# A change to a kernel

A Trainium2 kernel in raw Bass. Each change is traced through the code before it is run; then its result is given, and at the end why.

## The inputs

The reference program's inputs, by name, type and shape:

~~~text
x: float32 [12500, 96]
src: int32 [412500]
dst: int32 [412500]
edge_attr_4: float32 [412500, 4]
edge_weight1: float32 [412500, 1]
L0_gnn_W_l0: float32 [1, 96]
L0_gnn_b_l0: float32 [96]
L0_gnn_W_l1: float32 [96, 96]
L0_gnn_b_l1: float32 [96]
L0_gnn_W00: float32 [96, 96]
L0_gnn_b00: float32 [96]
L0_gnn_W01: float32 [96, 96]
L0_gnn_b01: float32 [96]
L0_gnn_W10: float32 [96, 96]
L0_gnn_b10: float32 [96]
L0_gnn_W11: float32 [96, 96]
L0_gnn_b11: float32 [96]
L1_gnn_W_node: float32 [96, 96]
L1_gnn_b_node: float32 [96]
L1_gnn_g_node: float32 [96]
L1_gnn_beta_node: float32 [96]
L1_gnn_W_edge: float32 [4, 96]
L1_gnn_b_edge: float32 [96]
L1_gnn_g_edge: float32 [96]
L1_gnn_beta_edge: float32 [96]
L1_gnn_W_msg: float32 [288, 96]
L1_gnn_b_msg: float32 [96]
L1_gnn_g_msg: float32 [96]
L1_gnn_beta_msg: float32 [96]
~~~

## The kernel

This version passes the check below. Parts that the changes do not touch are left out, as marked.

~~~python
from contextlib import ExitStack
import concourse.bass as bass
from concourse import mybir
F32 = mybir.dt.float32
BF16 = mybir.dt.bfloat16
I32 = mybir.dt.int32
ALU = mybir.AluOpType
ACT = mybir.ActivationFunctionType
AX_X = mybir.AxisListType.X
P = 128
T = 26
W = 112
R = 32
CH = 4
CHUNKS = [(t, min(CH, T - t)) for t in range(0, T, CH)]
NC_ = len(CHUNKS)
# ... lines 17 to 22 stand in the diff
UN = 10
EPS = 1e-5
def slabs_of(edges):
    return -(-edges // (T * P * V)) * V
def inner_steps(n, npad, slabs):
    halves, step = slabs // U, NODE_TILES * P
    steps = min((n * (halves - 1) // halves - P) // step, npad // step, halves - 1)
    return max(steps // (V // U) * (V // U), 0)
GROUPS = [(0, (NC_ + 1) // 2 - 1), ((NC_ + 1) // 2, NC_ - 1)]
# ... lines 32 to 34 left out
def need(eng, sem, count):
    if not isinstance(count, int) or count > 0:
        eng.wait_ge(sem, count)
# ... lines 38 to 57 left out
def staged(eng, iters, width, plan, ahead=None, start=None, side=()):
    parts = V // U
    half = width // parts
    def beside(k, late, q):
        h, at = q // half, q % half
        for place, stage in side:
            if late > 0 and place == at:
                stage((k - start) * parts + h)
            if (late > 1 or (late and h)) and place == at + half:
                stage((k - start) * parts + h - 1)
    def body(k, late):
        if ahead:
            ahead(k)
        for q in range(width):
            beside(k, late, q)
            for lag, stage in plan:
                if q >= lag:
                    stage(k, q - lag)
                elif not opening(k):
                    stage(k - 1, q - lag + width)
    phases(eng, iters, iters if start is None else start, body)
    for place, stage in side:
        if place >= half and start < iters:
            stage((iters - start) * parts - 1)
    for q in range(max(lag for lag, _ in plan)):
        for lag, stage in plan:
            if q < lag:
                stage(iters - 1, width + q - lag)
def chunk(q):
    t0, nt = CHUNKS[q % NC_]
    return q // NC_, q % NC_, t0, nt
def gnn_kernel(nc, a, out):
    NPAD, C = a["x_rows"].shape
    N = a["nodes"]
    E = a["edges"]
    S = slabs_of(E)
    ITERS = S // V
    STEP = NODE_TILES * P
    STEPS = NPAD // STEP
    TILES = NPAD // P
    EPAD = S * T * P
    C1 = C + 1
# ... lines 100 to 104 left out
    PAIRS = V // U
    FIRST = ITERS - inner_steps(N, NPAD, S) // PAIRS
    PIECE = COLS // ITERS
    assert STEPS % UN == 0 and COLS % ITERS == 0 and S <= P and N < NPAD and C + R <= P
    ctx = ExitStack()
    with ctx:
        def sb(name, shape, dt=F32, where=ctx):
            return where.enter_context(nc.sbuf_tensor(name, shape, dt))
        stage = [0]
        def pools(where, **banks):
            stage[0] += 1
            return {n: [where.enter_context(nc.psum_tensor(f"ps{stage[0]}_{n}{i}", [P, 512], F32)) for i in range(k)]
                    for n, k in banks.items()}
        class Sems(dict):
# ... lines 119 to 121 left out
            def __missing__(self, n):
                self[n] = nc.alloc_semaphore(f"{self.block}_{n}")
# ... lines 124 to 127 left out
        sums = sb("sums", [C1, NPAD])
        rel = sb("rel", [P, S * T])
# ... lines 130 to 133 left out
        ident = sb("ident", [P, P])
# ... lines 135 to 142 left out
        w_e0 = sb("w_e0", [C1, C])
        w_e1 = sb("w_e1", [C, C])
        w_conv = [[sb(f"w_conv{l}_{i}", [C1, C]) for i in range(2)] for l in range(2)]
        b_conv = [[sb(f"b_conv{l}_{i}", [C, 1]) for i in range(2)] for l in range(2)]
        w_wide = sb("w_wide", [C1, 3 * C])
# ... lines 148 to 158 left out
        sumsq = sb("sumsq", [P, CH * C])
# ... lines 160 to 169 left out
        near = nc.dram_tensor("near", (S, T * P), BF16, kind="Internal").ap()
# ... lines 171 to 179 left out
        def split(go, done, v, x, parts):
            for i, part in enumerate(parts):
                go(v.tensor_copy(part, x))
                done()
                if i < 2:
                    go(v.tensor_tensor(x, x, part, ALU.subtract))
                    done()
        with ExitStack() as st:
            dst_i = sb("dst_i", [P, S * T], I32, st)
            dst_n = sb("dst_n", [S, T * P], I32, st)
            near_f = sb("near_f", [S, T * P], F32, st)
            near_b = sb("near_b", [S, T * P], BF16, st)
            inside = sb("inside", [P, T * P], F32, st)
# ... lines 193 to 201 left out
            loads = [(ident, a["ident"]), (node_row, a["node_row"]), (first, a["first"]), (is_node, a["is_node"]),
# ... lines 203 to 206 left out
            for l in range(2):
                for i in range(2):
                    loads += [(w_conv[l][i], a[f"w_conv{l}_{i}"]), (b_conv[l][i], a[f"b_conv{l}_{i}"])]
            block = st.enter_context(nc.Block())
            @block.sync
            def _(sp):
# ... lines 213 to 224 left out
            def _(act):
# ... lines 226 to 229 left out
            def _(pe):
# ... lines 231 to 235 left out
            def _(v):
# ... lines 237 to 242 left out
                go(v.tensor_scalar(base_f[:], heads[:].rearrange("p (s c) -> p s c", c=NC_)[:, :, 0],
                                   float(N - W), 0.0, ALU.min, ALU.max))
# ... lines 245 to 259 left out
                rel3 = rel[:].rearrange("p (s t) -> p s t", t=T)
                go(v.tensor_tensor(rel3, rel3, base_all[:].unsqueeze(2).to_broadcast([P, S, T]), ALU.subtract))
                done()
                seen = inside[:, 0:S * T]
                go(v.tensor_scalar(seen, rel[:], 0.0, None, ALU.is_ge))
                done()
                go(v.scalar_tensor_tensor(out=seen, in0=rel[:], scalar=float(W), in1=seen,
                                          op0=ALU.is_lt, op1=ALU.mult, accum_out=tmp[:, 0:1]))
                v.wait_ge(s["near"], 16)
                for c, (t0, nt) in enumerate(CHUNKS):
                    go(v.tensor_scalar(near_f[:, t0 * P:(t0 + nt) * P], dst_n[:, t0 * P:(t0 + nt) * P],
# ... lines 271 to 280 left out
                go(v.tensor_scalar(tmp[0:1, 2:3], ps["count"][0][0:1, 0:1], ps["count"][0][0:1, 1:2], float(2 * E),
                                   ALU.add, ALU.is_equal))
# ... lines 283 to 286 left out
                done()
        def edge_pass(name, table, y=None, split_edges=False, stats=False, last=False):
            K = KE + 1 if last else KW
            HC = C + R if last else C
            M = C1 if last else C
            with ExitStack() as st:
                idx = [sb(f"{name}_idx{j}", [P, T], I32, st) for j in range(V)]
                got = [sb(f"{name}_got{j}", [P, T * C], F32, st) for j in range(V)]
                AT = 64 if stats else 0
# ... lines 296 to 304 stand in the diff
                if last:
                    w_q = [sb(f"{name}_w_q{r}", [P, NC_ * C], F32, st) for r in range(U)]
                    sq = [sb(f"{name}_sq{i}", [P, CH * C], F32, st) for i in range(2)]
                    spread = sb("spread", [C, P], F32, st)
                    slab_sq = sb("slab_sq", [C, S], F32, st)
                    tot = sb("tot", [P, 2 * C], F32, st)
                    mom = sb("mom", [P, 2 * C], F32, st)
                    var = sb("var", [P, C], F32, st)
                    nf_in = sb("nf_in", [P, NODE_TILES * C], F32, st)
                    q_idx = sb(f"{name}_q_idx", [P, T], I32, st)
                if stats:
                    srow = [row[r][0:KE, :] for r in range(U)]
                    feat = [sb(f"{name}_feat{i}", [C, CH * P], F32, st) for i in range(2)]
                    parts = sb(f"{name}_parts", [C, NC_ * 6], F32, st)
                    mv1 = sb(f"{name}_mv1", [C, 2], F32, st)
                    xs = sb("xs", [P, NODE_TILES * C], F32, st)
                    xt = sb("xt", [C1, STEP], F32, st)
# ... lines 322 to 330 left out
                if not last:
                    z = sb(f"{name}_z", [C1, STEP], F32, st)
                if split_edges:
# ... lines 334 to 337 left out
                    e_f = sb(f"{name}_e_f", [P, D * PIECE], F32, st)
                    e_p = sb(f"{name}_e_p", [P, 3 * D * PIECE], BF16, st)
                    hid_f = [sb(f"hid_f{i}", [k, C], F32, st) for i, k in enumerate((KW, KE))]
                    pick = [sb(f"pick{i}", [k, 3], F32, st) for i, k in enumerate((KW, KE))]
                    hid_p = [sb(f"hid_p{i}", [KE, C], BF16, st) for i in range(3)]
                    hid_t = sb("hid_t", [KE, C], F32, st)
                    tail_f = sb("tail_f", [KE + 1, R], F32, st)
                    hid_loads = [(hid_f[0], a["w_hid0"]), (hid_f[1], a["w_hid1"]), (pick[0], a["pick0"]),
                                 (pick[1], a["pick1"]), (tail_f, a["tail"])]
# ... lines 347 to 352 stand in the diff
                    return Q * k + q - 1
                def turn(k, j):
                    return PAIRS * k + j // U
                def load_rows(sp, r, slab):
                    src, n = (ea_parts, 3 * D + 1) if last else (w_parts, 4)
                    at = bass.ds(slab * (T * P), T * P)
                    for i in range(3):
                        sp.dma_start(row[r][AT + i * n:AT + (i + 1) * n, :], src[:, at]).then_inc(s[f"row{r}"], 16)
                    if last:
                        sp.dma_start(row[r][KE:KE + 1, :], near[bass.ds(slab, 1), :]).then_inc(s[f"row{r}"], 16)
                    if stats:
                        for i in range(3):
                            n = 3 * D + 1
                            sp.dma_start(srow[r][i * n:(i + 1) * n, :], ea_parts[:, at]).then_inc(s[f"srow{r}"], 16)
# ... lines 367 to 370 left out
                def hidden(pe, r, q, n):
                    t0, nt = CHUNKS[q % NC_]
                    need(pe, s["rhid"], n)
                    if last:
                        need(pe, s["hot_t"], n)
                    pe.matmul(ps["hid"][0][0:HC, 0:nt * P], w_hid[:], row[r][AT:AT + K, t0 * P:(t0 + nt) * P],
                              start=True, stop=True).then_inc(s["hid"], 1)
                def features(pe, r, q, b, n, free):
                    t0, nt = CHUNKS[q % NC_]
                    need(pe, s["rf"], n)
                    pe.matmul(ps["feat"][0][0:C, 0:nt * P], w_hid1[0:KE, 0:C], srow[r][:, t0 * P:(t0 + nt) * P],
                              start=True, stop=True).then_inc(s["f"], 1)
                def relu_hidden(act, q, b, n, free):
                    nt = CHUNKS[q % NC_][1]
                    act.wait_ge(s["hid"], n + 1)
                    need(act, s["pre"], free)
                    act.activation(hid[b][0:C, 0:nt * P], ps["hid"][0][0:C, 0:nt * P], ACT.Relu).then_inc(s["rhid"], 1)
                def relu_features(act, q, b, n, free):
                    nt = CHUNKS[q % NC_][1]
                    act.wait_ge(s["f"], n + 1)
                    need(act, s["bn"], free)
# ... lines 392 to 397 stand in the diff
                    act.wait_ge(s["add"], n + 1)
                    if last:
# ... lines 400 to 426 stand in the diff
                    nt = CHUNKS[q % NC_][1]
                    act.wait_ge(s["msg"], n + 1)
                    need(act, s["sumsq"], sq_free)
                    act.activation(tiles_of(sq[b], nt, C), tiles_of(msg[b], nt, C), ACT.Square).then_inc(s["sq"], 1)
                def batch_statistics(v, slab, q, b, n):
                    nt = CHUNKS[q % NC_][1]
                    c = q % NC_
                    v.wait_ge(s["rf"], n + 1)
                    if c == 0:
                        need(v, s["flush"], slab)
                    v.bn_stats(parts[:, c * 6:(c + 1) * 6], feat[b][:, 0:nt * P]).then_inc(s["bn"], 1)
                    if c == NC_ - 1:
                        v.wait_ge(s["bn"], n + 1)
                        need(v, s["keep"], slab)
                        v.nop(nofuse=True)
                        v.bn_aggr(mv1[:], parts[:]).then_inc(s["flush"], 1)
                        v.wait_ge(s["flush"], slab + 1)
                        v.tensor_copy(slab_mv[:, bass.ds(slab * 2, 2)], mv1[:]).then_inc(s["keep"], 1)
                def add_gathered(v, j, q, b, n):
                    t0, nt = CHUNKS[q % NC_]
                    v.wait_ge(s["pre"], n + 1)
                    at = ps["pre"][b][:, 0:nt * C]
                    v.tensor_tensor(at, at, got[j][:, t0 * C:(t0 + nt) * C], ALU.add).then_inc(s["add"], 1)
                def add_squares(v, q, b, n):
                    nt = CHUNKS[q % NC_][1]
                    v.wait_ge(s["sq"], n + 1)
                    need(v, s["sumsq"], n)
                    v.tensor_tensor(squares[:, 0:nt * C], squares[:, 0:nt * C], sq[b][:, 0:nt * C], ALU.add).then_inc(s["sumsq"], 1)
                def prepare(v):
# ... lines 456 to 465 stand in the diff
                        go(v.memset(xt[C:C1, :], 1.0))
                        go(v.memset(none[:], -3e38))
                        go(v.memset(zeros[:], 0.0))
                        for x in acc:
                            go(v.memset(x[:], 0.0))
                        done()
                    if last:
                        fold_edges(v)
                        norm_nodes(v)
                        v.memset(squares, 0.0)
                        for r in range(U):
                            v.tensor_copy(w_q[r][0:C, :].rearrange("p (k c) -> p k c", c=C),
                                          w_e1[:].unsqueeze(1).to_broadcast([C, NC_, C]))
                    if split_edges:
# ... lines 480 to 483 left out
                        go(v.memset(sums[C:C1, :], 0.0))
                        v.wait_ge(s["hf"], 16 * len(hid_loads))
                        for x, m, to in ((hid_f[0], pick[0], w_hid0[:]), (hid_f[1], pick[1], w_hid1[0:KE, 0:C])):
# ... lines 487 to 490 left out
                            go(v.scalar_tensor_tensor(out=hid_t[0:K, :], in0=hid_p[1][0:K, :], scalar=m[:, 1:2],
                                                      in1=hid_t[0:K, :], op0=ALU.mult, op1=ALU.add))
                            done()
                            go(v.scalar_tensor_tensor(out=to, in0=hid_p[2][0:K, :], scalar=m[:, 2:3], in1=hid_t[0:K, :],
                                                      op0=ALU.mult, op1=ALU.add))
# ... lines 496 to 500 left out
                def fold_edges(v):
                    go, done = chain(v, s["fold"])
# ... lines 503 to 505 left out
                    go(v.tensor_tensor(slab_sq[:], slab_sq[:], mv3[:, 1, :], ALU.add))
                    done()
                    go(v.tensor_reduce(tmp[0:C, 8:9], mv3[:, 0, :], AX_X, ALU.add))
                    go(v.tensor_reduce(tmp[0:C, 9:10], slab_sq[:], AX_X, ALU.add))
                    done()
                    go(v.tensor_scalar(tmp[0:C, 8:10], tmp[0:C, 8:10], float(T * P) / E, None, ALU.mult))
                    done()
                    fold(v, go, done, s["f_in"], s["f_out"], tmp[0:C, 8:9], tmp[0:C, 9:10], gb_edge)
                    go(v.tensor_copy(spread[:], lift[:, C:C1].to_broadcast([C, P])))
# ... lines 515 to 520 left out
                def norm_nodes(v):
                    go, done = chain(v, s["norm"])
                    for i in range(2):
                        go(v.tensor_tensor(tot[:, i * C:(i + 1) * C], acc[i][:, 0:C], acc[i][:, C:2 * C], ALU.add))
# ... lines 525 to 543 left out
                START = max(1, ITERS - STEPS // PAIRS) if last else FIRST
# ... lines 545 to 569 left out
                def turn_cols(i):
                    on_act.wait(nc.tensor, "sums", i)
                    for t in range(NODE_TILES):
                        mm = nc.tensor.transpose(ps["node"][0][:, t * C:(t + 1) * C], cols[:, t * P:(t + 1) * P], ident[0:C, 0:C])
                    on_pe.of(mm)
                def second_rows(i):
                    on_act.wait(nc.tensor, "z", i)
                    for t in range(NODE_TILES):
                        mm = nc.tensor.matmul(ps["node"][0][:, t * C:(t + 1) * C], z[:, t * P:(t + 1) * P], w_conv[l][1][:],
                                              start=True, stop=True)
                    on_pe.of(mm)
                def turn_x2(i):
                    on_dve.wait(nc.tensor, "x1", i)
                    for t in range(NODE_TILES):
                        mm = nc.tensor.transpose(ps["node"][0][0:C, t * P:(t + 1) * P], xs[:, t * C:(t + 1) * C], ident[:])
                    on_pe.of(mm)
                def message_products(i):
                    on_act.wait(nc.tensor, "xt", i)
                    for t in range(NODE_TILES):
                        mm = nc.tensor.matmul(ps["node"][0][:, t * 2 * C:(t + 1) * 2 * C], xt[:, t * P:(t + 1) * P],
                                              w_wide[:, 0:2 * C], start=True, stop=True)
                    on_pe.of(mm)
                def node_products(i):
                    on_act.wait(nc.tensor, "pq", i)
                    for t in range(NODE_TILES):
                        mm = nc.tensor.matmul(ps["node"][0][:, t * C:(t + 1) * C], xt[:, t * P:(t + 1) * P],
                                              w_wide[:, 2 * C:3 * C], start=True, stop=True)
                    on_pe.of(mm)
                def relu_z(i):
                    on_pe.wait(nc.scalar, "a", i)
                    on_act.of(nc.scalar.activation(z[0:C, :], ps["node"][0][0:C, 0:STEP], ACT.Relu, bias=b_conv[l][0][:]))
                def clear_sums(i):
                    on_act.of(nc.scalar.copy(sums[0:C, node_cols(i)], zeros[:]))
                def relu_cols(i):
                    on_pe.wait(nc.scalar, "b", i)
                    for to in (cols[:], sums[0:C, node_cols(i)]):
                        on_act.of(nc.scalar.activation(to, ps["node"][0][0:C, 0:STEP], ACT.Relu, bias=b_conv[l][1][:]))
# ... lines 607 to 613 left out
                def copy_x2(i):
                    on_dve.wait(nc.scalar, "x1", i)
                    on_act.of(nc.scalar.copy(node_y(i), xs[:]))
                    on_pe.wait(nc.scalar, "turn", i)
                    on_act.of(nc.scalar.copy(xt[0:C, :], ps["node"][0][0:C, 0:STEP]))
                def store_pq(i):
                    on_pe.wait(nc.scalar, "pq", i)
                    on_act.of(nc.scalar.copy(rows_out[:].rearrange("p h (t c) -> p t h c", c=C),
# ... lines 622 to 634 left out
                def residual(i):
# ... lines 636 to 638 left out
                    on_dve.of(v.scalar_tensor_tensor(out=node_y(i), in0=ps["node"][0][:, 0:NODE_TILES * C], scalar=0.0,
                                                     in1=node_y(i), op0=ALU.max, op1=ALU.add))
# ... lines 641 to 647 left out
                def layer_norm(i):
# ... lines 649 to 655 left out
                    for t in range(NODE_TILES):
                        on_dve.of(v.tensor_scalar(xs[:, t * C:(t + 1) * C], y[:, bass.ds((i * NODE_TILES + t) * C, C)],
                                                  rstd[:, t:t + 1], shift[:, t:t + 1], ALU.mult, ALU.add))
# ... lines 659 to 664 left out
                def add_nf(i):
                    v = nc.vector
                    on_dve.wait(v, "nf1", i)
                    on_dve.of(v.tensor_tensor(acc[0][:], acc[0][:], nf[:], ALU.add))
                    on_act.wait(v, "sq", i)
                    on_dve.of(v.tensor_tensor(acc[1][:], acc[1][:], nf_sq[:], ALU.add))
# ... lines 671 to 675 left out
                def add_features(i):
                    v = nc.vector
                    v.wait_ge(s["n_in"], 16 * (i + 1))
                    at = nf_in[:].rearrange("p (t c) -> p t c", c=C)
                    on_dve.of(v.tensor_tensor(at, at, node_g[:].unsqueeze(1).to_broadcast([P, NODE_TILES, C]), ALU.mult))
                    on_dve.wait(v, "scaled", i)
                    on_dve.of(v.tensor_tensor(node_y(i), node_y(i), nf_in[:], ALU.add))
# ... lines 683 to 694 left out
                def node_steps(eng, lo, summed):
# ... lines 696 to 708 left out
                    if stages and lo < STEPS:
                        with eng.Fori(lo, STEPS) as i:
                            for _, stage in stages:
                                stage(i)
                def sync_windows(sp):
                    def free(sem, k, j):
                        if not opening(k) or j >= U:
                            sp.wait_ge(s[sem], Q * k + NC_ * (j - U + 1))
                            sp.nop(nofuse=True)
                    def slab_idx(k, j):
                        if not opening(k):
                            for g in range(len(GROUPS)):
                                t0, t1 = group_tiles(g)
                                sp.wait_ge(s[f"got{j}{g}"], 16 * (t1 - t0) * k)
                                sp.nop(nofuse=True)
                        load_idx(sp, j, k * V + j)
                    def next_idx(k, j, final):
                        if j + LEAD < V:
                            if not opening(k):
                                slab_idx(k, j + LEAD)
                        elif not final:
                            slab_idx(k + 1, j + LEAD - V)
                    def slab_rows(k, j):
                        r = j % U
                        free("hid", k, j)
                        if stats:
                            free("f", k, j)
                        load_rows(sp, r, k * V + j)
                        if last:
                            free("pre", k, j)
                            for c in range(NC_):
                                h = sp.value_load(head_i[0:1, bass.ds((k * V + j) * NC_ + c, 1)], min_val=0, max_val=N - R)
                                sp.dma_start(w_q[r][C:C + R, c * C:(c + 1) * C], q_rows[bass.ds(h, R), :]).then_inc(s[f"q{r}"], 16)
                    def body(k, late, final=False):
                        if opening(k):
                            for j in range(V):
# ... lines 745 to 749 left out
                        for j in range(V):
                            if late and last and j % U == 0:
                                load_features(sp, (k - START) * PAIRS + j // U)
# ... lines 753 to 756 left out
                    phases(sp, ITERS - 1, START, body)
                    body(ITERS - 1, 2, final=True)
                    if split_edges:
# ... lines 760 to 762 left out
                        sp.wait_ge(s["eout"], 48 * ITERS)
# ... lines 764 to 776 left out
                def split_piece(v, k):
                    v.wait_ge(s["ef"], 16 * (k + 1))
                    need(v, s["eout"], 48 * k)
                    n = D * PIECE
                    for i in range(3):
                        part = e_p[:, i * n:(i + 1) * n]
                        ins = v.tensor_copy(part, e_f[:])
                        ins.then_inc(s["estep"] if i == 2 else s["ecut"], 1)
                        if i < 2:
                            v.wait_ge(s["ecut"], 4 * k + 2 * i + 1)
                            v.tensor_tensor(e_f[:], e_f[:], part, ALU.subtract).then_inc(s["ecut"], 1)
                            v.wait_ge(s["ecut"], 4 * k + 2 * i + 2)
                def gpsimd_windows(gp):
                    def body(k):
                        for j in range(V):
                            for g, (_, end) in enumerate(GROUPS):
                                if not opening(k):
                                    gp.wait_ge(s["add"], Q * (k - 1) + NC_ * j + end + 1)
# ... lines 795 to 801 left out
                    repeat(gp, ITERS, body)
                def tensor_windows(pe):
                    def hidden_rows(k, q):
                        j, c, _, _ = chunk(q)
                        r = j % U
                        if c == 0:
                            pe.wait_ge(s[f"row{r}"], ROWS * (turn(k, j) + 1))
                        hidden(pe, r, q, Q * k + q)
                        if stats:
                            if c == 0:
                                pe.wait_ge(s[f"srow{r}"], 48 * (turn(k, j) + 1))
                            features(pe, r, q, q % 2, Q * k + q, left(k, q))
                    def pre(k, q):
                        j, c, t0, nt = chunk(q)
                        pe.wait_ge(s["rhid"], Q * k + q + 1)
                        need(pe, s["part2"], left(k, q))
                        if last:
                            pe.wait_ge(s["hot_t"], Q * k + q + 1)
                            if c == 0:
                                pe.wait_ge(s[f"qc{j % U}"], turn(k, j) + 1)
                        for t in range(nt):
                            mm = pe.matmul(ps["pre"][q % 2][:, t * C:(t + 1) * C], hid[q % 2][0:P if last else C1, t * P:(t + 1) * P],
                                           w_q[j % U][:, c * C:(c + 1) * C] if last else w_e0[:], start=True, stop=True)
                        mm.then_inc(s["pre"], 1)
                    def segment(k, q):
                        j, c, t0, nt = chunk(q)
                        r = j % U
                        if c == 0:
                            need(pe, s[f"win{r}"], turn(k, j))
# ... lines 831 to 852 stand in the diff
                def vector_windows(v):
                    def near_rows(k, q):
                        nt = chunk(q)[3]
                        v.wait_ge(s["hid"], Q * k + q + 1)
# ... lines 857 to 872 stand in the diff
                        v.tensor_tensor(hot[q % 2][:, 0:nt * W].rearrange("p (t w) -> p t w", w=W),
                                        iota[:, 0:W].unsqueeze(1).to_broadcast([P, nt, W]),
                                        rel[:, bass.ds((k * V + j) * T + t0, nt)].unsqueeze(2).to_broadcast([P, nt, W]),
                                        ALU.is_equal).then_inc(s["hot"], 1)
                    def add_rows(k, q):
                        j, c, _, _ = chunk(q)
                        for g, (start, _) in enumerate(GROUPS):
                            if c == start:
                                t0, t1 = group_tiles(g)
                                v.wait_ge(s[f"got{j}{g}"], 16 * (t1 - t0) * (k + 1))
                        add_gathered(v, j, q, q % 2, Q * k + q)
                    def add_constants(k, q):
                        j, c, _, _ = chunk(q)
                        if c == 0:
                            r = j % U
                            v.wait_ge(s[f"q{r}"], 16 * NC_ * (turn(k, j) + 1))
# ... lines 889 to 902 stand in the diff
                           start=START, side=node_stages(v))
                NW = TILES
                def sync_general(sp):
                    if split_edges:
                        sp.wait_ge(s["wout"], 48)
                        def piece(k):
                            load_piece(sp, k)
                            store_parts(sp, k)
                        repeat(sp, ITERS, piece)
# ... lines 912 to 914 left out
                        sp.wait_ge(s["eout"], 48 * ITERS)
# ... lines 916 to 922 left out
                def gpsimd_general(gp):
                    def body(k):
                        need(gp, s["slab"], k)
# ... lines 926 to 929 left out
                        for t in range(T):
# ... lines 931 to 936 left out
                def tensor_general(pe):
                    def body(k):
# ... lines 939 to 941 left out
                        for c, (t0, nt) in enumerate(CHUNKS):
# ... lines 943 to 945 left out
                                features(pe, 0, c, 0, n, n)
                            pe.wait_ge(s["rhid"], n + 1)
                            need(pe, s["part2"], n)
                            for t in range(nt):
                                mm = pe.matmul(ps["pre"][0][:, t * C:(t + 1) * C], hid[0][0:C if last else C1, t * P:(t + 1) * P],
                                               (w_e1 if last else w_e0)[:], start=True, stop=True)
                            mm.then_inc(s["pre"], 1)
                            pe.wait_ge(s["part2"], n + 1)
                            pe.nop(nofuse=True)
# ... lines 955 to 962 stand in the diff
                def scalar_general(act):
                    def body(k):
                        for c in range(NC_):
                            n = k * NC_ + c
                            relu_hidden(act, c, 0, n, n)
# ... lines 968 to 974 stand in the diff
                def vector_general(v):
                    if split_edges:
                        repeat(v, ITERS, lambda k: split_piece(v, k))
                    def body(k):
                        need(v, s["slab"], k)
                        v.tensor_scalar(dst[:], rel[:, bass.ds(k * T, T)], base_all[:, bass.ds(k, 1)], None,
                                        ALU.add).then_inc(s["dst"], 1)
                        v.wait_ge(s["dst"], k + 1)
                        if last:
                            v.tensor_scalar(q_idx[:], dst[:], 0.0, None, ALU.max).then_inc(s["qidx"], 1)
                        for c, (t0, nt) in enumerate(CHUNKS):
# ... lines 986 to 991 left out
                            if c == 0:
                                v.wait_ge(s["got00"], 16 * T * (k + 1))
                            if last:
                                if c == 0:
                                    v.wait_ge(s["got10"], 16 * T * (k + 1))
                                at = got[0][:, t0 * C:(t0 + nt) * C]
                                v.tensor_tensor(at, at, got[1][:, t0 * C:(t0 + nt) * C], ALU.add).then_inc(s["qadd"], 1)
                                v.wait_ge(s["qadd"], 2 * n + 1)
                                at3 = at.rearrange("p (t c) -> p t c", c=C)
                                v.tensor_tensor(at3, at3, c_all[:].unsqueeze(1).to_broadcast([P, nt, C]), ALU.add).then_inc(s["qadd"], 1)
# ... lines 1002 to 1008 stand in the diff
                                v.wait_ge(s["off"], n * NW + w + 1)
                                v.tensor_tensor(hot[0][:, 0:nt * P].rearrange("p (t w) -> p t w", w=P),
                                                iota.unsqueeze(1).to_broadcast([P, nt, P]),
                                                off[:, 0:nt].unsqueeze(2).to_broadcast([P, nt, P]),
                                                ALU.is_equal).then_inc(s["hot"], 1)
                                v.wait_ge(s["win1"], n * NW + w + 1)
                                at = sums[0:M, bass.ds(w * P, P)]
                                v.tensor_tensor(at, at, ps["win"][0][0:M, 0:P], ALU.add).then_inc(s["win0"], 1)
                                v.wait_ge(s["win0"], n * NW + w + 1)
# ... lines 1018 to 1021 left out
                def both(eng, windows, general):
                    flag = eng.value_load(fits[:], min_val=0, max_val=1)
                    with eng.If(flag == 1):
                        windows(eng)
                        node_steps(eng, (ITERS - START) * PAIRS, [(s[f"win{r}"], ITERS * PAIRS) for r in range(U)])
# ... lines 1027 to 1030 left out
                def _(sp):
# ... lines 1032 to 1046 left out
                def _(gp):
                    both(gp, gpsimd_windows, gpsimd_general)
                @block.tensor
                def _(pe):
# ... lines 1051 to 1062 left out
                def _(act):
# ... lines 1064 to 1075 left out
                def _(v):
# ... lines 1077 to 1082 left out
        def moments(v, ready, count, sem, k, y, parts, some, mv):
            n = UN * NODE_TILES
            v.wait_ge(ready, count)
            need(v, sem, (2 * n + 1) * k)
            for t in range(n):
                v.bn_stats(parts[:, t * 6:(t + 1) * 6], y[:, bass.ds((k * n + t) * C, C)]).then_inc(sem, 1)
            v.wait_ge(sem, (2 * n + 1) * k + n)
            v.nop(nofuse=True)
            for t in range(n):
                v.bn_aggr(some[:, 2 * t:2 * t + 2], parts[:, t * 6:(t + 1) * 6]).then_inc(sem, 1)
# ... lines 1093 to 1103 left out
        def fold(v, go, done, sqrt_in, sqrt_out, mean, ex2, gb):
# ... lines 1105 to 1116 left out
            go(v.tensor_tensor(lift[:, C:C1], gb[:, 1:2], tmp[0:C, 5:6], ALU.subtract))
            done()
        def finish(y, mv):
            with ExitStack() as st:
                rstd = sb("o_rstd", [P, TILES], F32, st)
                shift = sb("o_shift", [P, TILES], F32, st)
                part = [sb(f"o_sum{i}", [C + 2, STEP], F32, st) for i in range(2)]
                one_b = sb("o_one_b", [1, C + 2], F32, st)
                parts = sb("o_parts", [P, UN * NODE_TILES * 6], F32, st)
# ... lines 1126 to 1132 left out
                def _(pe):
                    def add_up(k, q):
                        pe.wait_ge(s["sum"], UN * k + q + 1)
                        need(pe, s["y"], UN * k + q - 1)
                        for t in range(NODE_TILES):
                            mm = pe.matmul(ps["y"][q % 2][:, t * C:(t + 1) * C], part[q % 2][:, t * P:(t + 1) * P], w_fin[:],
                                           start=True, stop=True)
                        mm.then_inc(s["pe"], 1)
                    for i in range(CH):
                        mm = pe.matmul(ps["sq"][0][0:C, 0:1], sumsq[:, i * C:(i + 1) * C], ones[:, 0:1],
                                       start=(i == 0), stop=(i == CH - 1))
                    mm.then_inc(s["sq"], 1)
                    pe.wait_ge(s["f_in"], 2)
                    pe.matmul(ps["f"][0][0:C + 2, 0:C], lift[:], ident[0:C, 0:C], start=True, stop=False)
                    pe.matmul(ps["f"][0][0:C + 2, 0:C], one_b[:], node_b[0:1, :], start=False, stop=True).then_inc(s["f_pe"], 1)
                    pe.wait_ge(s["w"], 1)
                    staged(pe, iters, UN, [(0, add_up)])
                @block.scalar
                def _(act):
                    def copy_sums(k, q):
                        need(act, s["pe"], UN * k + q - 1)
                        act.copy(part[q % 2][0:C1, :], sums[:, bass.ds((k * UN + q) * STEP, STEP)]).then_inc(s["sum"], 1)
                    def normalize(k):
                        for t in range(1, n, 2):
                            tile = k * n + t
                            at = y[:, bass.ds(tile * C, C)]
                            act.activation(at, at, ACT.Identity, scale=rstd[:, bass.ds(tile, 1)],
# ... lines 1160 to 1163 left out
                    staged(act, iters, UN, [(0, copy_sums)])
# ... lines 1165 to 1169 left out
                def _(v):
                    def add_products(k, q):
                        v.wait_ge(s["pe"], UN * k + q + 1)
                        at = y[:, bass.ds((k * UN + q) * NODE_TILES * C, NODE_TILES * C)]
                        v.tensor_tensor(at, at, ps["y"][q % 2][:, 0:NODE_TILES * C], ALU.add).then_inc(s["y"], 1)
                        if q == UN - 1:
                            moments(v, s["y"], UN * (k + 1), s["st"], k, y, parts, some, mv)
                    def normalize(k):
                        for t in range(0, n, 2):
                            tile = k * n + t
                            at = y[:, bass.ds(tile * C, C)]
                            v.tensor_scalar(at, at, rstd[:, bass.ds(tile, 1)], shift[:, bass.ds(tile, 1)],
                                            ALU.mult, ALU.add).then_inc(s["n0"], 1)
                    go, done = chain(v, s["dve"])
                    go(v.tensor_reduce(tmp[0:C, 8:9], sums[0:C, :], AX_X, ALU.add))
                    for i in range(2):
                        go(v.memset(part[i][C:C + 2, :], 1.0))
# ... lines 1187 to 1189 left out
                    go(v.memset(one_b[:, C1:C + 2], 1.0))
# ... lines 1191 to 1194 left out
                    fold(v, go, done, s["f_in"], s["f_out"], tmp[0:C, 9:10], tmp[0:C, 10:11], gb_msg)
                    v.drain().then_inc(s["f_in"], 1)
                    go(v.tensor_scalar(w_fin[0:C, :], ident[0:C, 0:C], tmp[0:C, 4:5], None, ALU.mult))
# ... lines 1198 to 1201 left out
                    staged(v, iters, UN, [(0, add_products)])
# ... lines 1203 to 1206 left out
                def _(sp):
# ... lines 1208 to 1220 left out
def kernel(x, src, dst, edge_attr_4, edge_weight1, **w):
# ... lines 1222 to 1224 left out
    N, C = x.shape
    E = src.shape[0]
    S = slabs_of(E)
    EPAD = S * T * P
# ... lines 1229 to 1237 left out
    def parts_of(W, b):
        return np.tile(np.concatenate([W, W, W, b]), (3, 1))
    D = edge_attr_4.shape[1]
    rows = padded(x, NPAD, 0)
    src_p = padded(src, EPAD, NPAD - 1).reshape(S, T, P)
    dst_p = padded(dst, EPAD, -1).reshape(S, T, P)
    heads = dst_p[:, ::CH, 0]
    first_iter = S // U - inner_steps(N, NPAD, S)
    due = ((np.arange(S) // U - first_iter + 1) * NODE_TILES * P).astype(f32).reshape(1, -1)
# ... lines 1247 to 1251 left out
    arrays = {
        "x_rows": rows,
        "x_tiles": rows.reshape(-1, P, C).transpose(1, 0, 2).reshape(P, -1),
        "x_cols": rows.T,
        "src_t": src_p.transpose(0, 2, 1),
        "dst_t": dst_p.transpose(2, 0, 1).reshape(P, S * T),
        "dst_n": dst_p.reshape(S, T * P),
# ... lines 1259 to 1262 left out
        "ea_nat": padded(edge_attr_4, EPAD, 0).T.reshape(D, P, -1),
# ... lines 1264 to 1293 left out
~~~

## The check

Each version is built for the chip and then run in the instruction-level simulator with its race detector on. The run must end, and the outputs must be finite and agree with the reference within bounds. A version can fail by a data race, a semaphore race, a deadlock, NaN or inf, wrong values, a read of memory that it has not written, or a refusal by the build. The simulator fills memory that was never written with NaN and refuses most reads of bytes that still belong to an earlier tile.

## Change 1, to the kernel above

~~~diff
--- before.py
+++ after.py
@@ -17,6 +17,7 @@
 V = 4
 U = 2
 LEAD = 2
+NB = 4
 Q = V * NC_
 QH = U * NC_
 NODE_TILES = 2
@@ -296,9 +297,8 @@
                 row = [sb(f"{name}_row{r}", [AT + K, T * P], BF16, st) for r in range(U)]
                 hid = [sb(f"{name}_hid{i}", [P, CH * P], F32, st) for i in range(2)]
                 msg = [sb(f"{name}_msg{i}", [P, CH * C], F32, st) for i in range(2)] if last else None
-                part0 = [sb(f"{name}_part0_{i}", [P, CH * C1], BF16, st) for i in range(NC_)]
-                part1 = [sb(f"{name}_part1_{i}", [P, CH * C1], BF16, st) for i in range(2)]
-                part2 = [sb(f"{name}_part2_{i}", [P, CH * C1], BF16, st) for i in range(2)]
+                part = [sb(f"{name}_part{i}", [P, 3 * CH * C1], BF16, st) for i in range(NB)]
+                folded = sb(f"{name}_folded", [W, C1], F32, st)
                 hot = [sb(f"{name}_hot{i}", [P, CH * P], BF16, st) for i in range(2)]
                 dst = sb(f"{name}_dst", [P, T], F32, st)
                 off = sb(f"{name}_off", [P, CH], F32, st)
@@ -347,6 +347,7 @@
                 ps = pools(st, hid=1, pre=2, win=2, own=1, **(dict(feat=1, node=1) if stats else dict(f=1, tot=1) if last else dict(node=1)))
                 iota = ps["own"][0][:, CH * C:CH * C + P]
                 squares = ps["own"][0][:, 0:CH * C]
+                turned = [x[:, 512 - W:512] for x in ps["win"]]
                 s = Sems(st, name)
                 block = st.enter_context(nc.Block())
                 def left(k, q):
@@ -392,6 +393,9 @@
                     act.activation(feat[b][:, 0:nt * P], ps["feat"][0][0:C, 0:nt * P], ACT.Relu).then_inc(s["rf"], 1)
                 def tiles_of(x, nt, stride):
                     return x[:, 0:nt * stride].rearrange("p (t c) -> p t c", c=stride)[:, :, 0:C]
+                def part_of(q, i, nt):
+                    at = part[q % NB][:, i * CH * C1:i * CH * C1 + nt * C1]
+                    return at.rearrange("p (t c) -> p t c", c=C1)
                 def relu_message(act, q, b, n, free, part_free):
                     nt = CHUNKS[q % NC_][1]
                     m3 = tiles_of(ps["pre"][b], nt, C)
@@ -400,27 +404,29 @@
                         need(act, s["sq"], free)
                         act.activation(tiles_of(msg[b], nt, C), m3, ACT.Relu).then_inc(s["msg"], 1)
                     need(act, s["seg"], part_free)
-                    act.activation(tiles_of(part0[q % NC_], nt, C1), m3, ACT.Relu).then_inc(s["part0"], 1)
+                    act.activation(part_of(q, 0, nt)[:, :, 0:C], m3, ACT.Relu).then_inc(s["part0"], 1)
                 def subtract_first(v, q, b, n):
                     nt = CHUNKS[q % NC_][1]
                     v.wait_ge(s["part0"], n + 1)
                     m3 = tiles_of(ps["pre"][b], nt, C)
-                    v.scalar_tensor_tensor(out=m3, in0=m3, scalar=0.0, in1=tiles_of(part0[q % NC_], nt, C1),
+                    v.scalar_tensor_tensor(out=m3, in0=m3, scalar=0.0, in1=part_of(q, 0, nt)[:, :, 0:C],
                                            op0=ALU.max, op1=ALU.subtract).then_inc(s["rem"], 1)
-                def second_part(act, q, b, n, free):
+                def second_part(act, q, b, n):
                     nt = CHUNKS[q % NC_][1]
                     act.wait_ge(s["rem"], n + 1)
-                    need(act, s["seg"], free)
-                    act.copy(tiles_of(part1[b], nt, C1), tiles_of(ps["pre"][b], nt, C)).then_inc(s["part1"], 1)
-                def third_part(v, q, b, n, free):
+                    act.copy(part_of(q, 1, nt)[:, :, 0:C], tiles_of(ps["pre"][b], nt, C)).then_inc(s["part1"], 1)
+                def third_part(v, q, b, n):
                     nt = CHUNKS[q % NC_][1]
                     v.wait_ge(s["part1"], n + 1)
-                    need(v, s["seg"], free)
-                    v.tensor_tensor(tiles_of(part2[b], nt, C1), tiles_of(ps["pre"][b], nt, C), tiles_of(part1[b], nt, C1),
+                    v.tensor_tensor(part_of(q, 2, nt)[:, :, 0:C], tiles_of(ps["pre"][b], nt, C), part_of(q, 1, nt)[:, :, 0:C],
                                     ALU.subtract).then_inc(s["part2"], 1)
-                def sum_window(pe, bank, hot_b, width, parts, t, start, stop):
-                    for i, part in enumerate(parts):
-                        mm = pe.matmul(bank[0:M, 0:width], part[:, t * C1:t * C1 + M], hot_b[:, t * width:(t + 1) * width],
+                def sum_tile(pe, bank, hot_b, q, t, start, stop):
+                    parts = part[q % NB][:].rearrange("p (i x) -> p i x", i=3)[:, :, t * C1:t * C1 + M]
+                    return pe.matmul(bank[0:W, 0:3 * M].rearrange("p (i c) -> p i c", i=3), hot_b[:, t * W:(t + 1) * W], parts,
+                                     start=start, stop=stop)
+                def sum_columns(pe, bank, hot_b, q, t, start, stop):
+                    for i in range(3):
+                        mm = pe.matmul(bank[0:M, 0:P], part_of(q, i, CH)[:, t, 0:M], hot_b[:, t * P:(t + 1) * P],
                                        start=start and i == 0, stop=stop and i == 2)
                     return mm
                 def square_message(act, q, b, n, sq_free):
@@ -456,10 +462,9 @@
                     v.tensor_copy(iota, node_row[:])
                     for i in range(2):
                         v.memset(hid[i][64:P, :], 1.0)
-                        v.memset(part1[i][:], 0.0)
-                        v.memset(part2[i][:], 0.0)
-                    for x in part0:
-                        v.memset(x[:], 1.0)
+                    for x in part:
+                        v.memset(x[:, 0:CH * C1], 1.0)
+                        v.memset(x[:, CH * C1:3 * CH * C1], 0.0)
                     if stats:
                         go, done = chain(v, s["zero"])
                         go(v.memset(z[C:C1, :], 1.0))
@@ -831,22 +836,26 @@
                         pe.wait_ge(s["part2"], Q * k + q + 1)
                         pe.wait_ge(s["hot"], Q * k + q + 1)
                         for t in range(nt):
-                            mm = sum_window(pe, ps["win"][r], hot[q % 2], W, (part0[q % NC_], part1[q % 2], part2[q % 2]), t,
-                                            t0 + t == 0, t0 + t == T - 1)
+                            mm = sum_tile(pe, ps["win"][r], hot[q % 2], q, t, t0 + t == 0, t0 + t == T - 1)
                         mm.then_inc(s["seg"], 1)
+                    def turn_window(k, q):
+                        j, c, _, _ = chunk(q)
+                        if c == NC_ - 1:
+                            pe.wait_ge(s["fold"], k * V + j + 1)
+                            pe.transpose(turned[j % U][0:M, :], folded[:, 0:M], ident[0:W, 0:W]).then_inc(s["turned"], 1)
                     def summed(i):
                         for r in range(U):
                             pe.wait_ge(s[f"win{r}"], i + START * PAIRS)
-                    staged(pe, ITERS, Q, [(0, hidden_rows), (1, pre), (3, segment)],
+                    staged(pe, ITERS, Q, [(0, hidden_rows), (1, pre), (4, turn_window), (3, segment)],
                            start=START, side=([] if last else [(4, summed)]) + node_stages(pe))
                 def scalar_windows(act):
                     plan = [(0, lambda k, q: relu_hidden(act, q, q % 2, Q * k + q, left(k, q)))]
                     if stats:
                         plan += [(0, lambda k, q: relu_features(act, q, q % 2, Q * k + q, left(k, q)))]
                     def message(k, q):
-                        part_free = Q * k + q - NC_ + 1
+                        part_free = Q * k + q - NB + 1
                         relu_message(act, q, q % 2, Q * k + q, left(k, q), part_free)
-                    plan += [(2, lambda k, q: second_part(act, q, q % 2, Q * k + q, left(k, q))), (1, message)]
+                    plan += [(2, lambda k, q: second_part(act, q, q % 2, Q * k + q)), (1, message)]
                     if last:
                         plan += [(1, lambda k, q: square_message(act, q, q % 2, Q * k + q, left(k, q)))]
                     staged(act, ITERS, Q, plan, start=START, side=node_stages(act))
@@ -857,16 +866,24 @@
                         need(v, s["pre"], left(k, q))
                         v.tensor_scalar(hid[q % 2][C:C + R, 0:nt * P], ps["hid"][0][C:C + R, 0:nt * P],
                                         0.0, None, ALU.is_equal).then_inc(s["hot_t"], 1)
+                    def fold_window(k, q):
+                        j, c, _, _ = chunk(q)
+                        if c == NC_ - 1:
+                            bank = ps["win"][j % U]
+                            v.wait_ge(s["seg"], Q * k + q + 1)
+                            need(v, s["turned"], k * V + j)
+                            v.tensor_reduce(folded[:, 0:M], bank[0:W, 0:3 * M].rearrange("p (i c) -> p c i", i=3), AX_X,
+                                            ALU.add).then_inc(s["fold"], 1)
                     def add_window(k, q):
                         j, c, _, _ = chunk(q)
                         if c < NC_ - 1:
                             return
                         b = v.value_load(base_i[0:1, bass.ds(k * V + j, 1)], min_val=0, max_val=N - W)
                         r = j % U
-                        v.wait_ge(s["seg"], Q * k + q + 1)
+                        v.wait_ge(s["turned"], k * V + j + 1)
                         need(v, s[f"win{1 - r}"], turn(k, j) + r)
                         at = sums[0:M, bass.ds(b, W)]
-                        v.tensor_tensor(at, at, ps["win"][r][0:M, 0:W], ALU.add).then_inc(s[f"win{r}"], 1)
+                        v.tensor_tensor(at, at, turned[r][0:M, :], ALU.add).then_inc(s[f"win{r}"], 1)
                     def one_hot(k, q):
                         j, _, t0, nt = chunk(q)
                         need(v, s["seg"], left(k, q))
@@ -889,14 +906,14 @@
                             at = w_q[r][C:C + R, :].rearrange("p (k c) -> p k c", c=C)
                             v.tensor_tensor(at, at, ps["f"][0][C:C + R, 0:C].unsqueeze(1).to_broadcast([R, NC_, C]),
                                             ALU.add).then_inc(s[f"qc{r}"], 1)
-                    plan = [(3, lambda k, q: third_part(v, q, q % 2, Q * k + q, left(k, q))),
-                            (4, add_window), (2, one_hot)]
+                    plan = [(3, lambda k, q: third_part(v, q, q % 2, Q * k + q)),
+                            (4, fold_window), (2, one_hot)]
                     if last:
                         plan += [(0, near_rows)]
                     plan += [(2, lambda k, q: subtract_first(v, q, q % 2, Q * k + q))]
                     if stats:
                         plan += [(0, lambda k, q: batch_statistics(v, k * V + chunk(q)[0], q, q % 2, Q * k + q))]
-                    plan += [(1, add_rows)]
+                    plan += [(1, add_rows), (4, add_window)]
                     if last:
                         plan += [(0, add_constants), (2, lambda k, q: add_squares(v, q, q % 2, Q * k + q))]
                     staged(v, ITERS, Q, plan, ahead=(lambda k: split_piece(v, k)) if split_edges else None,
@@ -955,8 +972,7 @@
                             with pe.Fori(0, NW) as w:
                                 pe.wait_ge(s["hot"], n * NW + w + 1)
                                 for t in range(nt):
-                                    mm = sum_window(pe, ps["win"][0], hot[0], P, (part0[c], part1[0], part2[0]), t,
-                                                    t == 0, t == nt - 1)
+                                    mm = sum_columns(pe, ps["win"][0], hot[0], c, t, t == 0, t == nt - 1)
                                 mm.then_inc(s["win1"], 1)
                             pe.drain().then_inc(s["seg"], 1)
                     repeat(pe, S, body)
@@ -968,7 +984,7 @@
                             if stats:
                                 relu_features(act, c, 0, n, n)
                             relu_message(act, c, 0, n, n, n)
-                            second_part(act, c, 0, n, n)
+                            second_part(act, c, 0, n)
                             if last:
                                 square_message(act, c, 0, n, n)
                     repeat(act, S, body)
@@ -1002,7 +1018,7 @@
                                 v.wait_ge(s["qadd"], 2 * n + 2)
                             add_gathered(v, 0, c, 0, n)
                             subtract_first(v, c, 0, n)
-                            third_part(v, c, 0, n, n)
+                            third_part(v, c, 0, n)
                             with v.Fori(0, NW) as w:
                                 v.tensor_scalar(off[:, 0:nt], dst[:, t0:t0 + nt], first[:, bass.ds(w, 1)], None,
                                                 ALU.subtract).then_inc(s["off"], 1)
~~~

### Trace

1. The hunks, in order.
 - `NB = 4` is new.
 - `part0/part1/part2` become `part`, NB SBUF buffers of 3*CH*C1 bf16. `folded` [W, C1] F32 is new.
 - `turned` names the last W columns of each `ps["win"]` bank.
 - `part_of` is a new view. `relu_message`, `subtract_first`, `second_part` and `third_part` use it, and the last two lose their `seg` waits.
 - `sum_window` becomes `sum_tile` (windows) and `sum_columns` (general).
 - `prepare` sets `part` to 1.0 and 0.0.
 - PE gains `turn_window` at lag 4, with semaphores `fold` and `turned`. `part_free` uses NB.
 - Vector gains `fold_window` at lag 4. `add_window` moves to the end of the slot and waits `turned`.
 - General-path calls drop one argument.

2. Shapes. T = 26 and CH = 4 give NC_ = 7 and Q = 28. `v.memset(hid[i][64:P, :], 1.0)` together with the ones row used by `hid[...][0:C1]` suggests C = 64, hence C1 = 65. M is 64, or 65 in the last pass. `sum_tile` writes `bank[0:112, 0:3*M]`, columns 0 to 194 at most. `turned` is columns 400 to 511. They do not overlap, and both fit a 2 KiB bank. The stationary operand `hot_b` is [128, 112], the moving one [128, 3, 65], both bf16: legal. The transpose is fp32 with `ident[0:W, 0:W]`, giving [M, 112]: legal. SBUF per partition: 11*520 = 5720 bytes before, 4*1560 + 260 = 6500 now; growth is small.

3. Does a part slot get overwritten before its matmul reads it? Act writes slot q%4 at global chunk n after `need(act, s["seg"], n - 3)`, so chunk n-4 has been summed. 28 % 4 = 0 keeps the slots consistent across k. `second_part` follows `rem`, which follows `part0`, so the first `seg` wait covers the slot for the later parts too; `third_part` follows `part1`. In the general path part_free is n, stricter still. Closed.

4. Who writes the ones column? `v.memset(x[:, 0:CH * C1], 1.0)` gives column C of part 0 a 1. Parts 1 and 2 are zeroed over both remaining thirds. `part_of(q, 0, nt)[:, :, 0:C]` never touches column C. The counts sum correctly for M = 65.

5. Accumulation in the bank. The group opens at `t0 + t == 0` and closes at tile 25. The transpose for window j lands in bank j%2, and the Trainium skill's PSUM page says a first matmul clears bits for a whole bank on its quadrants. Can it fall inside the group of window j+2? `segment` at c == 0 does `need(pe, s[f"win{r}"], turn(k, j))`, and `win{r}` comes from `add_window`, which is meant to follow `turned`. PE program order also puts turn_window(6) at slot 10 and segment(14) at slot 17. Safe.

6. Deadlock check at slot 10 of k = 0. Vector: third_part(7), fold_window(6), ..., add_rows(9), add_window(6). PE: hidden(10), pre(9), turn_window(6), segment(7). fold_window(6) needs seg ≥ 7, from PE slot 9. pre(9) needs part2 ≥ 8, from third_part(7), which stands before the fold. turn_window then waits for the fold; add_window(6) waits for turned ≥ 1 from PE slot 10. No cycle. At the end the epilogue runs q = 0..3, with segment(27) at q = 2 and fold, turn and add of 27 at q = 3. `summed` at place 4 follows slot 3, where the previous window 3 is added. No hang.

7. Semaphore values. `turn_window` waits `pe.wait_ge(s["fold"], k * V + j + 1)`, that is 1, 2, 3, 4 in the first trip and 4k+1 onward later. `fold_window` adds one per window. Does any other line increment `fold`? Yes: `fold_edges` opens with `go, done = chain(v, s["fold"])`. `s = Sems(st, name)` is one dictionary per edge pass, and `__missing__` allocates only for a key not yet held, so both uses get the same semaphore.

8. When does that happen? `prepare` calls `fold_edges(v)` under `if last:`. In the earlier passes `fold` starts from 0 and the wait counts hold. In the last pass vector issues the chain first. The body of `chain` is left out, but its use (`go` given an instruction, `done` waiting) only makes sense if `go` increments the semaphore it received. Printed `go` calls include the slab_sq add, two reduces, the scale and the `spread` copy, plus those inside `fold`, some on left-out lines: at least five increments before the first window.

9. First trip of the last pass: `fold` is already ≥ 5 when PE reaches turn_window(0, 6). The wait for 1 is met by old increments. Does another wait order PE behind fold_window(6)? The waits before it on PE are rhid, hot_t, qc, part2 and hot. The freshest vector signal is part2 ≥ 8 from third_part(7), the instruction just before fold_window(6). Nothing later than that is required. So the transpose reads `folded[:, 0:65]` with no order against `tensor_reduce` writing it.

10. The same instruction also writes bank `win[0]` partitions 0 to 64 while vector may read `bank[0:112, 0:195]`. The PSUM page states that a TensorE write and a VectorE read in one bank and quadrant at once collide. After the reduce, `add_window` waits `turned`, which can likewise arrive from a transpose of stale data. The offset stays for every window, the wait being met early by the chain's count.

11. Could this be called a semaphore race instead? All increments of `fold` come from vector, in its own queue order, so no two engines compete; the count is simply offset. The unordered pair is the memory access. On the first window `folded` may still be unwritten, so NaN could be read too, but the missing order exists on every schedule.

12. Weighing. Shapes, slots, accumulation groups and the slot order of the engines hold. The reused key `fold` makes the last pass's transpose unordered with the reduce on `folded` and with its read of the window bank. The forecast is a data race in the last edge pass, with NaN as the next symptom.

Verdict before the run: it fails with a data race (chance of passing: 5 in 100).

### Result

The version failed with a data race.

~~~text
RaceCondition: Single-core race (core 0)
READ(last_folded) without proper synchronization with prior op WRITE(last_folded) which is DVE instruction #9583, but this READ is only synchronized with DVE instructions through #9582.
Prior Instruction I-25491 : DVE TensorReduce wait:S[last_seg]>=7 out=[dt.float32@last_folded_set:[[97, 112], [1, 97]]] in=[dt.float32@ps4_win0_set:[[512, 112], [1, 97], [97, 3]]] op=AluOpType.add axis=AxisListType.X  update:S[last_fold]++1
Current Instruction I-21071 :  PE Matmult wait:S[last_fold]>=1 out=[dt.float32@ps4_win0_set+400:[[512, 97], [1, 112]]] in=[dt.float32@ident_set:[[128, 112], [1, 112]], dt.float32@last_folded_set:[[97, 112], [1, 97]]] start_tensor_calc=True stop_tensor_calc=True is_transpose=True tile_size=(128, 128) tile_position=(0, 0)  update:S[last_turned]++1
~~~

## Trying a fix

Steps 7 to 9 found it. The PE Matmult waits only S[last_fold]>=1 and is ordered through DVE #9582, while the TensorReduce writing last_folded is #9583. The window handshake needs a semaphore of its own at both printed ends, so that only reduces count.

~~~diff
--- before.py
+++ after.py
@@ -842,5 +842,5 @@
                         j, c, _, _ = chunk(q)
                         if c == NC_ - 1:
-                            pe.wait_ge(s["fold"], k * V + j + 1)
+                            pe.wait_ge(s["wfold"], k * V + j + 1)
                             pe.transpose(turned[j % U][0:M, :], folded[:, 0:M], ident[0:W, 0:W]).then_inc(s["turned"], 1)
                     def summed(i):
@@ -874,5 +874,5 @@
                             need(v, s["turned"], k * V + j)
                             v.tensor_reduce(folded[:, 0:M], bank[0:W, 0:3 * M].rearrange("p (i c) -> p c i", i=3), AX_X,
-                                            ALU.add).then_inc(s["fold"], 1)
+                                            ALU.add).then_inc(s["wfold"], 1)
                     def add_window(k, q):
                         j, c, _, _ = chunk(q)
~~~

`wfold` starts at 0 and only `fold_window` raises it, so the wait for k * V + j + 1 names exactly the reduce of that window, and `turned` guards the next write of `folded`. The message's 97 makes C1 97: 3 * 97 = 291 columns, still below 400. The patch costs one more semaphore per pass. Left-out lines could use `turned` or hide another fault in the last pass, but the counts and slot order hold. Chance of passing: 88 in 100.

The patched version passed the check.

The run confirms that window waits and reduces now match on `wfold`; the patched version was not run on a chip. It cures the fault and gives up no part of the change and no overlap that was valid. The forecast's "one more semaphore per pass" is false: the first pass has no printed `fold_edges` call, so there `wfold` only replaces `fold`, and only the last pass holds one more. The try's "only `fold_window` raises it" holds for the printed lines and rests on no left-out line using the name `wfold`; the passing run agrees with that.

## Why change 1 failed

The deciding rule, from the code and the message, is that a wait proves its producer only if its number allows for every other increment of that semaphore that can land before the producer's own. Before the change no printed line waited on the `fold_edges` key for a window: `add_window` waited for `seg` and read the bank directly.

A chip could give wrong values too: the Trainium skill's architecture page says engines synchronize only through semaphores, so the transpose can take stale or unwritten `folded`. Not run on a chip.

The trace in hindsight. The forecast was right. Steps 7 to 9 decided it: shared key, early count, `part2` as the last evidence.

Step 1's "moves to the end of the slot" does not hold in the last pass, where `add_constants` and `add_squares` are appended after `add_window`. Step 2 guessed "suggests C = 64, hence C1 = 65"; the message shows 97, so C = 96. Its "M is 64, or 65 in the last pass" is 96, or 97, and its "[128, 3, 65]" is [128, 3, 97]. Its "columns 0 to 194" is 0 to 290, still below 400, and "5720 bytes before" is 8536, growing not to "6500" but to 9700. Step 4's "M = 65" is 97. Step 9's "`folded[:, 0:65]`" is 0:97, and its list of the waits before the transpose leaves out `row{r}`, which DMAs raise and which does not order PE behind the reduce. Step 10's "partitions 0 to 64" is 0 to 96, and its "`bank[0:112, 0:195]`" is 0:291.

Step 8 rested on the left-out `chain`; the message implies the early increments, though not their number. The bank conflict of step 10 and the unwritten read of step 11 come from the same early wait, so the patched version has neither.

To carry over. When a change adds a semaphore under a name in a dictionary that allocates on first use, search every user of that name in the same pass, setup helpers included, and check that no other increment can land before the one that a new wait stands for, unless the wait's number allows for it.
